# A change to a kernel

A Trainium2 kernel in raw Bass. Each change is traced through the code before it is run; then its result is given, and at the end why.

## The inputs

From the reference program:

~~~python
kernel_name = 'mk_decoder_preln_d4_seqx_r8_9ecb3f'
~~~

The reference program's inputs, by name, type and shape:

~~~text
x: float32 [32, 128, 128]
ctx_768: float32 [32, 120, 96]
mask_BxS2_bk0: bool [32, 120]
mask_BxS_bf1: bool [32, 128]
mask_BxS2_bf1: bool [32, 120]
L0_attn_in_proj: float32 [128, 64]
L0_attn_out_proj: float32 [64, 128]
L0_attn_frequencies: float32 [64]
L0_attn_decays: float32 [64]
L0_attn_ss_W: float32 [128, 128]
L0_attn_ss_b: float32 [128]
L0_attn_gate_W: float32 [128, 128]
L0_attn_gate_b: float32 [128]
L0_attn_fin_W: float32 [128, 128]
L0_attn_fin_b: float32 [128]
L0_xattn_Wq: float32 [128, 128]
L0_xattn_bq: float32 [128]
L0_xattn_Wk: float32 [96, 128]
L0_xattn_bk: float32 [128]
L0_xattn_Wv: float32 [96, 128]
L0_xattn_bv: float32 [128]
L0_xattn_Wo: float32 [128, 128]
L0_xattn_bo: float32 [128]
L0_xattn_ln_gamma: float32 [128]
L0_xattn_ln_beta: float32 [128]
L0_ffn_router_w: float32 [8, 128]
L0_ffn_w_gate: float32 [8, 128, 512]
L0_ffn_w_up: float32 [8, 128, 512]
L0_ffn_w_down: float32 [8, 512, 128]
L1_attn_Wproj: float32 [128, 384]
L1_attn_bproj: float32 [384]
L1_attn_W0: float32 [8, 8]
L1_attn_ln_g: float32 [8]
L1_attn_ln_b: float32 [8]
L1_attn_gn_g: float32 [128]
L1_attn_gn_b: float32 [128]
L1_attn_Wout: float32 [128, 128]
L1_attn_bout: float32 [128]
L1_xattn_ln_x_g: float32 [96]
L1_xattn_ln_x_b: float32 [96]
L1_xattn_ln_l_g: float32 [128]
L1_xattn_ln_l_b: float32 [128]
L1_xattn_qn_g: float32 [64]
L1_xattn_kn_g: float32 [64]
L1_xattn_Wq: float32 [128, 128]
L1_xattn_Wkv: float32 [256, 96]
L1_xattn_Wlkv: float32 [256, 128]
L1_xattn_Wo: float32 [128, 128]
L1_xattn_bo: float32 [128]
L1_ffn_gate_w: float32 [64, 128]
L1_ffn_gate_b: float32 [64]
L1_ffn_w1: float32 [64, 88, 128]
L1_ffn_w2: float32 [64, 128, 88]
L1_ffn_w3: float32 [64, 88, 128]
L1_ffn_ws1: float32 [176, 128]
L1_ffn_ws2: float32 [128, 176]
L1_ffn_ws3: float32 [176, 128]
L2_attn_W_qkv: float32 [384, 128]
L2_attn_W_out: float32 [128, 128]
L2_attn_b_out: float32 [128]
L2_xattn_Wq: float32 [128, 128]
L2_xattn_Wk: float32 [96, 128]
L2_xattn_Wv: float32 [96, 128]
L2_xattn_W_film_in: float32 [128, 256]
L2_xattn_b_film_in: float32 [256]
L2_xattn_W_film_out: float32 [128, 256]
L2_xattn_b_film_out: float32 [256]
L2_xattn_g_norm_in: float32 [128]
L2_xattn_b_norm_in: float32 [128]
L2_xattn_g_norm_out: float32 [128]
L2_xattn_b_norm_out: float32 [128]
L2_xattn_g_ffn: float32 [128]
L2_xattn_b_ffn: float32 [128]
L2_xattn_W1: float32 [128, 512]
L2_xattn_b1: float32 [512]
L2_xattn_W2: float32 [512, 128]
L2_xattn_b2: float32 [128]
L2_xattn_log_dt: float32 [128]
L2_xattn_A_re: float32 [128, 64]
L2_xattn_A_im: float32 [128, 64]
L2_xattn_C_re: float32 [128, 64]
L2_xattn_C_im: float32 [128, 64]
L2_xattn_D_skip: float32 [128]
L2_xattn_mod_gate: float32 []
L2_ffn_router_w: float32 [8, 128]
L2_ffn_actor_w1: float32 [50, 128]
L2_ffn_actor_b1: float32 [50]
L2_ffn_actor_w2: float32 [6, 50]
L2_ffn_actor_b2: float32 [6]
L2_ffn_gate_w: float32 [8, 336, 128]
L2_ffn_up_w: float32 [8, 336, 128]
L2_ffn_down_w: float32 [8, 128, 336]
L3_attn_gamma: float32 [128]
L3_attn_w_qkv: float32 [128, 3072]
L3_attn_w_out: float32 [1024, 128]
L3_xattn_q_w: float32 [128, 128]
L3_xattn_q_b: float32 [128]
L3_xattn_kv_w: float32 [96, 256]
L3_xattn_kv_b: float32 [256]
L3_xattn_proj_w: float32 [128, 128]
L3_xattn_proj_b: float32 [128]
L3_ffn_W_up: float32 [512, 128]
L3_ffn_W_down: float32 [128, 512]
L3_ffn_W_q: float32 [512, 128]
L3_ffn_keys: float32 [4, 64, 2, 64]
L3_ffn_down_embed: float32 [512, 128]
L3_ffn_up_embed: float32 [512, 128]
~~~

## The kernel

This version passes the check below. Parts that the changes do not touch are left out, as marked.

~~~python
from collections import namedtuple
from contextlib import ExitStack, contextmanager
import numpy as np
import concourse.bass as bass
from concourse import mybir
F32 = mybir.dt.float32
BF16 = mybir.dt.bfloat16
I32 = mybir.dt.int32
U8 = mybir.dt.uint8
U32 = mybir.dt.uint32
ALU = mybir.AluOpType
ACT = mybir.ActivationFunctionType
AX = mybir.AxisListType
NB, S, D = 32, 128, 128
SC, DC = 120, 96
P = 128
# ... lines 17 to 40 left out
        def sb(name, shape, dt=F32):
            return ctx.enter_context(nc.sbuf_tensor(f"{label}_{name}", shape, dt))
        def ps(name, shape, dt=F32):
            return ctx.enter_context(nc.psum_tensor(f"{label}_{name}", shape, dt))
# ... lines 45 to 106 left out
PER = 4
def skewed(eng, depth, n=NB, per=PER):
# ... lines 109 to 113 left out
        return lambda lag: [(i * per + (head + k - lag), (k - lag) % per)]
    for t in range(head):
        yield fixed(t)
    with eng.Fori(0, loops) as i:
        for k in range(per):
            yield running(i, k)
    for t in range(head + loops * per, n + depth):
        yield fixed(t)
def halved(eng, depth, n=2 * NB, per=PER):
    head = -(-depth // per) * per
    loops = (n - head) // per
    def fixed(t):
        return lambda lag: [((t - lag) // 2, (t - lag) % 2, t - lag, (t - lag) % per)] if 0 <= t - lag < n else []
    def running(i, k):
        return lambda lag: [(i * (per // 2) + (head + k - lag) // 2, (k - lag) % 2, i * per + (head + k - lag), (k - lag) % per)]
    for t in range(head):
        yield fixed(t)
    with eng.Fori(0, loops) as i:
        for k in range(per):
            yield running(i, k)
    for t in range(head + loops * per, n + depth):
        yield fixed(t)
def written_out(depth, n=NB, per=PER):
    def fixed(t):
        return lambda lag: [(t - lag, (t - lag) % per)] if 0 <= t - lag < n else []
    for t in range(n + depth):
        yield fixed(t)
# ... lines 141 to 146 stand in the diff
        ins.then_inc(self.sem, 1)
        return self.n
    def need(self, n):
        self.eng.wait_ge(self.sem, n)
def turns_removed(dve, chain, arg, n):
    chain(dve.tensor_scalar(n, arg, float(1 / (2 * np.pi)), ROUND, ALU.mult, ALU.add))
    chain(dve.tensor_scalar(n, n, ROUND, None, ALU.subtract))
    for part in TWO_PI:
        chain(dve.scalar_tensor_tensor(out=arg, in0=n, scalar=-part, in1=arg, op0=ALU.mult, op1=ALU.add))
    chain(dve.tensor_scalar(arg, arg, 3.1415925, -3.1415925, ALU.min, ALU.max))
def flip_vector(R, dve, s, T):
    E = T.router.shape[1]
    for i in range(NB // 4 // U):
        for u, b, n in held(i):
            if b == 1:
                norm_rest(R, dve, s)
            for r in range(4):
                last = normalised(R, dve, b * 4 + r, T.xhat[:, u, r])
            last.then_inc(s.xhat_ready, 1)
        for u, b, n in held(i):
            dve.wait_ge(s.logits_psum, n)
            dve.tensor_copy(T.logits[:, bass.ds(b * 4, 4), :], T.p_r[:, u, 0:4 * E].rearrange("p (r e) -> p r e", r=4)).then_inc(s.logits_ready, 1)
def flip_tensor(R, pe, s, T):
    E = T.router.shape[1]
    with pe.Fori(0, NB // 4 // U) as i:
        for u, b, n in held(i):
            pe.wait_ge(s.xhat_ready, n)
# ... lines 174 to 317 left out
def l0_attn(nc, R, A):
    NS, GROUP = 64, 32
    kernel_rows = nc.dram_tensor("kernel_rows", (P, 2 * S), F32, kind="Internal").ap()
    with phase(nc, "l0_attn", SSM + "var_ready rstd_ready shift_ready k_in w_in vchain decay_ready phase_ready trig_ready envelope_ready "
# ... lines 322 to 342 left out
        with nc.Block() as block:
# ... lines 344 to 360 left out
            def _(pool):
                roots_first(R, pool, s)
                roots_rest(R, pool, s)
                pool.wait_ge(s.conv_copied, 4)
                with pool.Fori(0, NB // 2 // U) as i:
                    for u, b, n in held(i):
                        pool.wait_ge(s.xhat_ready, n)
                        pool.tensor_copy(yrow[:, u], pair(y, b)).then_inc(s.y_ready, 1)
# ... lines 369 to 439 left out
            def _(pe):
# ... lines 441 to 446 left out
                with pe.Fori(0, NB // 2 // U) as i:
                    for u, b, n in held(i):
                        pe.wait_ge(s.xhat_ready, n)
                        pe.wait_ge(s.y_ready, n)
                        for k, rows in enumerate((xhat, yrow)):
# ... lines 452 to 472 left out
def l0_xattn(nc, R, A):
    H, HD, SUB = 16, 8, 4
    SCALE = HD ** -0.5
    with phase(nc, "l0_xattn", "var_ready rstd_ready shift_ready w_in ones_set vchain pchain xhat_ready ctx_ready xT_psum xT_ready "
# ... lines 477 to 489 left out
        p_s, p_a, p_c, p_av, p_r = ps("p_s", [P, 4, SUB * P]), ps("p_a", [P, 512]), ps("p_c", [P, 512]), ps("p_av", [P, SUB, P]), ps("p_r", [P, SUB, P])
        with nc.Block() as block:
            @block.sync
            def _(sp):
                load(sp, A, s.w_in, [(wq, "L0_xattn_Wq"), (wo, "L0_xattn_Wo"), (bq, "L0_xattn_bq"), (bo, "L0_xattn_bo"),
                                     (gam, "L0_xattn_ln_gamma"), (bet, "L0_xattn_ln_beta"), (head4, "c_head4")])
                for n, c in (("k", 0), ("v", P)):
                    sp.dma_start(wkv[0:DC, c:c + P], A[f"L0_xattn_W{n}"]).then_inc(s.w_in, DMA)
                    sp.dma_start(wkv[DC:DC + 1, c:c + P], A[f"L0_xattn_b{n}"]).then_inc(s.w_in, DMA)
                sp.wait_ge(s.empty_ready, 2)
                rows = BLOCKS0 // CLEAR0
                for c in range(CLEAR0):
                    sp.dma_start(R.slots0.rearrange("(p a) d -> p a d", p=P)[:, c * rows:(c + 1) * rows], empty[:]).then_inc(s.cleared, DMA)
                sp.wait_ge(s.cleared, CLEAR0 * DMA)
            @block.gpsimd
            def _(pool):
# ... lines 506 to 511 left out
                for t, item in enumerate(skewed(pool, 5)):
# ... lines 513 to 533 left out
            def _(dve):
# ... lines 535 to 541 left out
                for t, item in enumerate(skewed(dve, 5)):
# ... lines 543 to 591 left out
            def _(act):
                act.wait_ge(s.ones_set, 1)
                for item in skewed(act, 5):
# ... lines 595 to 600 left out
                    for b, u in item(3):
                        act.wait_ge(s.powers_ready, b + 1)
                        act.wait_ge(s.scores_psum, b + 1)
                        act.activation(E[0:SC, u % 2, 0:2], p_s[0:SC, 0:2], ACT.Exp, scale=kscale[0:SC, u:u + 1]).then_inc(s.exp_ready, 1)
# ... lines 605 to 612 left out
                    for b, u in item(3):
                        act.activation(E[0:SC, u % 2, 2:4], p_s[0:SC, 2:4], ACT.Exp, scale=kscale[0:SC, u:u + 1]).then_inc(s.exp_ready, 1)
# ... lines 615 to 618 left out
            def _(pe):
                pe.wait_ge(s.w_in, 11 * DMA)
                for item in skewed(pe, 5):
# ... lines 622 to 625 left out
                    for b, u in item(3):
                        pe.wait_ge(s.qT_ready, b + 1)
                        for m in range(SUB):
                            for j in range(4):
                                mm = pe.matmul(p_s[0:SC, j, m * P:(m + 1) * P], kTm[32 * j:32 * j + 32, u, m], qT[32 * j:32 * j + 32, u % 2],
# ... lines 631 to 672 left out
def l0_route(nc, R, A, tab):
    E, REGION = 8, NB * P
    with phase(nc, "l0_route", "var_ready rstd_ready shift_ready w_in vchain xhat_ready xT_psum xT_ready logits_psum top_ready picks_ready "
                   "pair_ready cum_psum cum_taken slot_ready") as (s, sb, ps):
        router, base, first = sb("router", [P, E]), sb("base", [P, E]), sb("first", [P, E])
        lower, lowerb, onesb, dest = sb("lower", [P, P]), sb("lowerb", [P, P], BF16), sb("onesb", [P, P], BF16), sb("dest", [P, NB, 2])
# ... lines 679 to 685 left out
        with nc.Block() as block:
            @block.sync
            def _(sp):
                load(sp, A, s.w_in, [(router, "L0_ffn_router_w"), (lower, "c_before"), (dest, "c_dest2"), (first, "c_first"),
                                     (steps, "c_steps"), (order, "c_order"), (upto, "c_upto")])
            @block.gpsimd
            def _(pool):
                roots_first(R, pool, s)
                roots_rest(R, pool, s)
                last = pool.to_reg(BLOCKS0 * P - 1)
                for b in range(NB):
                    pool.wait_ge(s.slot_ready, b + 1)
                    for k in range(2):
                        pool.indirect_dma_start(R.slots0, bass.IndirectOffsetOnAxis(ap=slot[:, b, k:k + 1], axis=0), x2[:, b % PER, k], None,
                                                bounds_check=last, oob_is_err=False).then_inc(R.sent0[b % PER], DMA)
                for u in range(PER):
                    pool.wait_ge(R.sent0[u], NB // PER * 2 * DMA)
            @block.vector
            def _(dve):
                chain = Steps(dve, s.vchain)
                norm_begin(R, dve, s)
                chain(dve.memset(onesb[:], 1.0))
# ... lines 708 to 711 left out
                for t, item in enumerate(skewed(dve, 6)):
# ... lines 713 to 752 left out
            def _(act):
                act.wait_ge(s.w_in, 7 * DMA)
                for item in skewed(act, 6):
# ... lines 756 to 767 left out
            def _(pe):
                pe.wait_ge(s.w_in, 7 * DMA)
                for item in skewed(pe, 6):
                    for b, u in item(2):
                        pe.wait_ge(s.picks_ready, b + 1)
                        pe.matmul(p_b[:, 0:E], lowerb[:], pb[:, u % 2], start=True, stop=True)
                        pe.matmul(p_b[:, E:2 * E], onesb[:], pb[:, u % 2], start=True, stop=True).then_inc(s.cum_psum, 1)
# ... lines 775 to 783 left out
def l0_experts(nc, R, A, ys, tab):
    E, F, V = 8, 4, 4
    TARGETS = NB * P * 2
    with phase(nc, "l0_experts", "x0 x1 x2 x3 w0 w1 w2 w3 xT_psum+4 xT_ready meta_ready+4 gate_psum up_psum+4 silu_ready h_ready down_in down_psum y_ready") as (s, sb, ps):
# ... lines 788 to 793 left out
        with nc.Block() as block:
            @block.sync
            def _(sp):
                sp.dma_start(down[:], A["L0_ffn_w_down"].rearrange("e p n -> p e n")).then_inc(s.down_in, DMA)
                with sp.Fori(0, TILES0 // V) as i:
                    for u in range(V):
                        j = i * V + u
                        source = sp.value_load(tab[0:1, 0, bass.ds(j, 1)], min_val=0, max_val=E * NB)
                        expert = sp.value_load(tab[0:1, 1, bass.ds(j, 1)], min_val=0, max_val=E - 1)
                        sp.wait_ge(s.xT_psum, j + 1)
                        sp.wait_ge(s.meta_ready, j + 1)
                        sp.dma_start(x[:, u], blocks[bass.ds(source, 1)].rearrange("a p d -> p (a d)")).then_inc(x_in[u], DMA)
                        sp.wait_ge(s.up_psum, j + 1)
                        sp.dma_start(w[:, u], A["L0_ffn_w"][bass.ds(expert, 1)].rearrange("a p n -> p (a n)")).then_inc(w_in[u], DMA)
            @block.gpsimd
            def _(pool):
                last = pool.to_reg(TARGETS - 1)
                for j in range(TILES0):
                    pool.wait_ge(s.y_ready, j + 1)
                    pool.indirect_dma_start(ys, bass.IndirectOffsetOnAxis(ap=to[:, j % V], axis=0), y[:, j % V], None,
                                            bounds_check=last, oob_is_err=False).then_inc(R.stored0[j % V], DMA)
                for v in range(V):
                    pool.wait_ge(R.stored0[v], TILES0 // V * DMA)
            @block.vector
            def _(dve):
                for item in skewed(dve, 6, TILES0):
                    for b, u in item(0):
                        dve.wait_ge(x_in[u], (b - u) * (DMA // V) + DMA)
                        after(dve, R.stored0[u], (b - u) * (DMA // V))
                        dve.tensor_copy(part[:, u], x[:, u, D + 1:D + 2])
                        dve.tensor_copy(to[:, u], x[:, u, D:D + 1]).then_inc(s.meta_ready, 1)
                    for b, u in item(1):
                        dve.wait_ge(s.up_psum, b + (V + 1))
                        dve.wait_ge(s.silu_ready, b + 1)
                        dve.tensor_tensor(h[:, u % 2], sg[:, u % 2], p_u[:, u % 2], ALU.mult).then_inc(s.h_ready, 1)
            @block.scalar
            def _(act):
                act.activation(table[:], R.ones[:, 0:1], ACT.Silu)
                for item in skewed(act, 6, TILES0):
                    for b, u in item(0):
                        act.wait_ge(s.xT_psum, b + (V + 1))
                        act.activation(xT[:, u % 2], p_x[:, 0:P], ACT.Copy).then_inc(s.xT_ready, 1)
                    for b, u in item(1):
                        act.wait_ge(s.gate_psum, b + 1)
                        act.activation(sg[:, u % 2], p_g[:, u % 2], ACT.Silu).then_inc(s.silu_ready, 1)
                    for b, u in item(2):
                        act.wait_ge(s.down_psum, b + 1)
                        act.wait_ge(s.meta_ready, b + (V + 1))
                        act.activation(y[:, u], p_y[:, 0:P], ACT.Copy, scale=part[:, u]).then_inc(s.y_ready, 1)
            @block.tensor
            def _(pe):
                pe.wait_ge(s.down_in, DMA)
                for item in skewed(pe, 6, TILES0):
# ... lines 847 to 865 left out
                                           down[:, bass.ds(expert, 1), f * P:(f + 1) * P].rearrange("p a n -> p (a n)"),
                                           start=(f == 0), stop=(f == F - 1))
                        mm.then_inc(s.down_psum, 1)
def l0_combine(nc, R, A, ys):
    K, V = 2, 4
    with phase(nc, "l0_combine", "vchain got0 got1 got2 got3 got_added") as (s, sb, ps):
        got, total = sb("got", [P, V, G, K * D]), sb("total", [P, G, D])
        got_in = [s.got0, s.got1, s.got2, s.got3]
        rows = ys.rearrange("(b p k) d -> p b (k d)", p=P, k=K)
        with nc.Block() as block:
            @block.sync
            def _(sp):
                for n in range(NG):
                    after(sp, s.got_added, n + 1 - V)
                    sp.dma_start(got[:, n % V], rows[:, n * G:(n + 1) * G]).then_inc(got_in[n % V], DMA)
            @block.vector
            def _(dve):
                chain = Chain(dve, s.vchain)
                for n in range(NG):
                    dve.wait_ge(got_in[n % V], (n // V + 1) * DMA)
                    dve.tensor_tensor(total[:], got[:, n % V, :, 0:D], got[:, n % V, :, D:2 * D], ALU.add).then_inc(s.got_added, 1)
                    dve.wait_ge(s.got_added, n + 1)
                    chain(dve.tensor_tensor(R.x[:, n * G:(n + 1) * G], R.x[:, n * G:(n + 1) * G], total[:], ALU.add))
                    for q in range(G):
                        last = dve.bn_stats(R.bn[:, q], R.x[:, n * G + q])
                    chain(last)
                    for q in range(G):
# ... lines 893 to 898 stand in the diff
        tab = ctx.enter_context(nc.sbuf_tensor("l0_tab", [P, 2, TILES0], U32))
        l0_route(nc, R, A, tab)
        l0_experts(nc, R, A, ys, tab)
        l0_combine(nc, R, A, ys)
PHASES.append(l0_ffn)
def layout_l0_ffn(a):
    spread = lambda v: np.ascontiguousarray(np.broadcast_to(np.asarray(v, np.float32), (P, *np.shape(v))))
    down = a["L0_ffn_w_down"].reshape(8, 4, P, P).transpose(0, 2, 1, 3).reshape(8, P, 512)
    return {
        "L0_ffn_router_w": transposed(a, "L0_ffn_router_w"),
        "L0_ffn_w": np.ascontiguousarray(np.concatenate([a["L0_ffn_w_gate"], a["L0_ffn_w_up"]], 2)), "L0_ffn_w_down": np.ascontiguousarray(down),
        "c_dest2": ((np.arange(NB)[None, :, None] * P + np.arange(P)[:, None, None]) * 2 + np.arange(2)[None, None, :]).astype(np.float32),
        "c_first": spread(np.arange(8) * NB * P), "c_steps": spread(np.arange(NB) * P), "c_order": spread(np.arange(TILES0)),
        "c_upto": spread(np.tril(np.ones((8, 8))))}
LAYOUTS.append(layout_l0_ffn)
def l1_attn(nc, R, A):
    H, HD, SUB = 16, 8, 4
    W = 2 * P
    PAIRS = NB // 2
    with phase(nc, "l1_attn", "var_ready rstd_ready shift_ready w_in blocks_ready composed vchain xhat_ready xT_psum xT_ready kq_psum kq_ready "
                   "proj_psum proj_read scores1_psum keys_ready scores2_psum queries_ready zeros_set sq1_ready var1_ready std1_ready dz1_ready "
                   "step1T_psum step1T_read step1_psum z2_ready sq2_ready var2_ready std2_ready dz2_ready step2T_psum step2T_read step2_psum sums_ready mean_psum centred_ready sq3_ready "
                   "squares_ready sqmean_psum gnvar_ready gnstd_ready ctx_ready ctxT_psum ctxT_ready out_psum out_taken xb_ready") as (s, sb, ps):
        wproj, bproj = sb("wproj", [P, 5 * P]), sb("bproj", [P, 5 * P])
        bparts, bpart, brest, ones3 = sb("bparts", [3, 3 * P], BF16), sb("bpart", [3, 3 * P], BF16), sb("brest", [3, 3 * P]), sb("ones3", [3, P], BF16)
        wT, bqk, bwide = sb("wT", [P, W]), sb("bqk", [P, 2]), sb("bwide", [P, 2, P])
        head4, bhead = sb("head4", [P, SUB]), sb("bhead", [P, 2, SUB])
        wout, bd, bdm, bdc, bout, upper = (sb(n, [P, P]) for n in ("wout", "bd", "bdm", "bdc", "bout", "upper"))
# ... lines 927 to 936 left out
        p_s, p_x, p_y, p_z, p_w = ps("p_s", [P, 4, 512]), ps("p_x", [P, 512]), ps("p_y", [P, 512]), ps("p_z", [P, 512]), ps("p_w", [P, 512])
# ... lines 938 to 949 left out
        scores = p_s[:].rearrange("p j (m t) -> p (j m) t", m=SUB)
        with nc.Block() as block:
            @block.sync
            def _(sp):
                load(sp, A, s.w_in, [(wT, "L1_attn_Wkq_T"), (bqk, "L1_attn_bkq"), (wout, "L1_attn_Wout"), (bd, "L1_attn_W0"),
                                     (bdm, "c_blocks8"), (bout, "L1_attn_bout"), (upper, "c_upper"), (head4, "c_head4"),
                                     (g, "L1_attn_ln_g"), (lnb, "L1_attn_ln_b"), (gng, "L1_attn_gn_g"), (gnb, "L1_attn_gn_b")])
                sp.dma_start(wproj[:, 0:3 * P], A["L1_attn_Wproj"]).then_inc(s.w_in, DMA)
                sp.dma_start(bproj[:, 0:3 * P], A["L1_attn_bproj"]).then_inc(s.w_in, DMA)
            @block.gpsimd
            def _(pool):
                roots_first(R, pool, s)
                roots_rest(R, pool, s)
                pool.wait_ge(s.composed, 2)
                for item in skewed(pool, 4, PAIRS):
                    for b, u in item(3):
                        after(pool, s.out_taken, b)
                        pool.tensor_tensor(side(xb[:]), pair(R.x, b), both(bout), ALU.add).then_inc(s.xb_ready, 1)
            @block.vector
            def _(dve):
# ... lines 970 to 992 left out
                chain(dve.tensor_tensor(bout[:], bout[:], p_z[:, 0:P], ALU.add))
# ... lines 994 to 1025 left out
                for item in skewed(dve, 4, PAIRS):
# ... lines 1027 to 1031 left out
                    for b, u in item(2):
                        dve.wait_ge(s.step1_psum, b + 1)
                        dve.tensor_tensor(z2[:], z[u], p_z[:, 0:W], ALU.subtract).then_inc(s.z2_ready, 1)
# ... lines 1035 to 1079 left out
            def _(act):
                act.wait_ge(s.shift_ready, 1)
                act.wait_ge(s.blocks_ready, 1)
                for item in skewed(act, 4, PAIRS):
# ... lines 1084 to 1116 left out
                            act.activation(proj[:, u, :, r], p_y[:, 0:3 * P].rearrange("p (c n) -> p c n", n=P), ACT.Copy).then_inc(s.proj_read, 1)
                        act.wait_ge(s.proj_read, b * 2 + 2)
                        act.activation(sq1[:], z[u], ACT.Square).then_inc(s.sq1_ready, 1)
                    for b, u in item(1):
                        act.wait_ge(s.step1T_psum, b + 1)
                        act.activation(sT1[:], p_z[:, 0:W], ACT.Copy).then_inc(s.step1T_read, 1)
                    for b, u in item(3):
                        act.wait_ge(s.gnvar_ready, b + 1)
                        act.activation(st3[:, 1], st3[:, 0], ACT.Sqrt).then_inc(s.gnstd_ready, 1)
                    for b, u in item(2):
                        act.wait_ge(s.step2T_psum, b + 1)
                        act.activation(sT2[:], p_w[:, 0:W], ACT.Copy).then_inc(s.step2T_read, 1)
            @block.tensor
            def _(pe):
                def scored(u, r, c):
                    for j in range(4):
                        rows = slice(32 * j, 32 * j + 32)
                        mm = pe.matmul(p_s[:, j], kT[rows, u % 2, r * P:(r + 1) * P], kqTm[rows, u % 2, c, r].rearrange("p m t -> p (m t)"), start=True, stop=True)
                    return mm
                def applied(out, a, dz):
                    for r in range(2):
                        for m in range(SUB):
                            for j in range(4):
                                mm = pe.matmul(out[32 * j:32 * j + 32, r * P:(r + 1) * P], dz[:, 4 * r + j, SUB * m:SUB * (m + 1)].rearrange("p n e -> p (n e)"),
                                               a[:, r, SUB * j + m], start=(m == 0), stop=(m == SUB - 1))
                    return mm
                def rows_of(out, sT):
# ... lines 1144 to 1157 stand in the diff
                            mm = pe.transpose(p_x[:, r * P:(r + 1) * P], xhat[:, r * P:(r + 1) * P], R.ident[:])
                        mm.then_inc(s.xT_psum, 1)
                    for b, u in item(0):
                        pe.wait_ge(s.xT_ready, b + 1)
                        after(pe, s.proj_read, b * 2)
                        pe.matmul(p_y[:, 0:W], wproj[:, P:W], xT[:], start=True, stop=True)
                        pe.matmul(p_y[:, W:2 * W], wproj[:, 0:P], xT[:], start=True, stop=True).then_inc(s.kq_psum, 1)
                    for b, u in item(4):
                        pe.wait_ge(s.ctx_ready, b + 1)
                        for r in range(2):
                            mm = pe.transpose(p_x[:, W + r * P:W + (r + 1) * P], qw[u][:, r * P:(r + 1) * P], R.ident[:])
                        mm.then_inc(s.ctxT_psum, 1)
                    for b, u in item(3):
                        pe.wait_ge(s.sums_ready, b + 1)
                        pe.matmul(p_w[:, W:W + 2 * H], R.ones[:], gs[:, 0], start=True, stop=True).then_inc(s.mean_psum, 1)
                    for b, u in item(1):
                        pe.wait_ge(s.keys_ready, b * 2 + 2)
                        scored(u, 0, 1).then_inc(s.scores2_psum, 1)
                    for b, u in item(4):
                        pe.wait_ge(s.ctxT_ready, b + 1)
                        for r in range(2):
                            mm = pe.matmul(p_x[:, r * P:(r + 1) * P], cT[:, r * P:(r + 1) * P], wout[:], start=True, stop=True)
                        mm.then_inc(s.out_psum, 1)
                    for b, u in item(0):
                        pe.wait_ge(s.kq_ready, b + 1)
                        for r in range(2):
                            if r == 1:
                                pe.wait_ge(s.proj_read, b * 2 + 1)
                            pe.matmul(p_y[:, 0:3 * P], xT[:, r * P:(r + 1) * P], wproj[:, W:5 * P], start=True, stop=False)
                            pe.matmul(p_y[:, 0:3 * P], ones3[:], bparts[:], start=False, stop=True).then_inc(s.proj_psum, 1)
                    for b, u in item(1):
                        pe.wait_ge(s.dz1_ready, b + 1)
                        applied(p_z, keys, dz1[:, u % 2]).then_inc(s.step1T_psum, 1)
# ... lines 1191 to 1196 left out
                    for b, u in item(1):
                        pe.wait_ge(s.step1T_read, b + 1)
                        rows_of(p_z, sT1).then_inc(s.step1_psum, 1)
# ... lines 1200 to 1215 left out
    W, b = a["L1_attn_Wproj"], a["L1_attn_bproj"]
# ... lines 1217 to 1228 left out
def l1_xattn(nc, R, A, xb, ys, xTall):
# ... lines 1230 to 1232 left out
    with phase(nc, "l1_xattn", "var_ready rstd_ready var2_ready rstd2_ready w_in set_ready gammas_ready vchain pchain ctxvar_ready ctxrstd_ready z_ready "
# ... lines 1234 to 1240 left out
        ctxt, m4, mneg, onesb = sb("ctxt", [SC, NB, DC]), sb("m4", [1, NB, SC // 4], U32), sb("mneg", [1, NB, SC], BF16), sb("onesb", [1, P], BF16)
# ... lines 1242 to 1258 left out
        p_s, p_e, p_o = ps("p_s", [P, H, 512]), ps("p_e", [P, 4, P]), ps("p_o", [P, 512])
        with nc.Block() as block:
# ... lines 1261 to 1278 left out
            def _(pool):
# ... lines 1280 to 1286 left out
                for t, item in enumerate(written_out(9)):
# ... lines 1288 to 1318 left out
            def _(dve):
# ... lines 1320 to 1323 left out
                chain(dve.memset(onesb[:], 1.0))
# ... lines 1325 to 1347 left out
                for t, item in enumerate(skewed(dve, 9)):
# ... lines 1349 to 1396 left out
                    for b, u in item(3):
                        dve.wait_ge(s.scores_psum, b + 1)
                        chain(dve.tensor_reduce(nm[:], p_s[:, :, 0:K], AX.X, ALU.max, negate=True))
# ... lines 1400 to 1429 left out
            def _(act):
# ... lines 1431 to 1433 left out
                for item in skewed(act, 9):
# ... lines 1435 to 1448 left out
                    for b, u in item(3):
                        act.wait_ge(s.shift_ready, b + 1)
                        for h in range(H):
                            e = act.activation(E[:, h], p_s[:, h, 0:K], ACT.Exp, bias=nb[:, h:h + 1], scale=rms[:, u, h:h + 1])
# ... lines 1453 to 1480 left out
            def _(pe):
                pe.wait_ge(s.w_in, 16 * DMA)
                pe.wait_ge(s.gammas_ready, 1)
                for t, item in enumerate(skewed(pe, 9)):
# ... lines 1485 to 1506 left out
                    for b, u in item(3):
                        pe.wait_ge(s.qkT_ready, b + 1)
                        for h in range(H):
                            e = slice(h * HD, (h + 1) * HD)
                            pe.matmul(p_s[:, h, 0:K], qT[e], kT[e], start=True, stop=False, skip_group_check=True)
                        for h in range(H):
                            mm = pe.matmul(p_s[:, h, P:K], onesb[:], row(mneg, b), start=False, stop=True, skip_group_check=True)
# ... lines 1514 to 1674 left out
            def _(sp):
                for n in range(NP):
                    after(sp, s.xT_psum, n + 1 - V)
                    after(sp, s.meta_ready, n + 1 - V)
                    sp.dma_start(x[:, n % V], xs[n]).then_inc(x_in[n % V], DMA)
                    after(sp, s.hid_psum, n + 1 - V)
                    sp.dma_start(w13[:, n % V], A["L1_ffn_w13"][n]).then_inc(up_in[n % V], DMA)
                    after(sp, s.y_psum, n + 1 - V)
                    sp.dma_start(w2[:, n % V], A["L1_ffn_w2"][n]).then_inc(down_in[n % V], DMA)
            @block.gpsimd
            def _(pool):
                last = pool.to_reg(TARGETS - 1)
                for n in range(NP):
                    pool.wait_ge(s.y_ready, n + 1)
                    pool.indirect_dma_start(ys, bass.IndirectOffsetOnAxis(ap=to[:, n % V], axis=0), y[:, n % V], None,
                                            bounds_check=last, oob_is_err=False).then_inc(R.stored[n % V], DMA)
                for v in range(V):
                    pool.wait_ge(R.stored[v], NP // V * DMA)
# ... lines 1693 to 1708 left out
            def _(dve):
                for item in written_out(1, NP, V):
                    for n, u in item(1):
                        dve.wait_ge(s.silu_ready, n + 1)
                        after(dve, s.y_psum, n - 1)
                        dve.tensor_tensor(h[:, n % 2], sg[:, n % 2], p_h[0:FP, n % 2, P:2 * P], ALU.mult).then_inc(s.h_ready, 1)
                    for n, u in item(0):
                        dve.wait_ge(x_in[u], (n // V + 1) * DMA)
                        after(dve, R.stored[u], n // V * DMA)
                        dve.tensor_copy(part[:, u], x[:, u, D + 1:D + 2])
                        dve.tensor_copy(to[:, u], x[:, u, D:D + 1]).then_inc(s.meta_ready, 1)
# ... lines 1720 to 1744 left out
def l1_out(nc, R, A, ys, xTall):
    K, V, FC, FP, SPLIT, eps = 6, 4, 2, 88, 3, 1e-6
    PAIRS, W, M = NB // 2, 2 * P, P + 1
    with phase(nc, "l1_out", "w_in got0 got1 got2 got3 vchain pchain gate_psum up_psum silu_ready h_ready got_added down_psum x_added var_ready rstd_ready shift_ready "
# ... lines 1749 to 1761 left out
        with nc.Block() as block:
            @block.sync
            def _(sp):
                for tile, name in ((wg, "L1_ffn_ws1"), (wu, "L1_ffn_ws3"), (wd, "L1_ffn_ws2")):
                    sp.dma_start(tile[:], A[name][0:1].rearrange("a p n -> p (a n)")).then_inc(s.w_in, DMA)
                load(sp, A, s.w_in, [(wqkv, "L2_attn_W_qkv"), (wout, "L2_attn_W_out"), (bout, "L2_attn_b_out")])
                for n in range(PAIRS):
                    after(sp, s.got_added, n + 1 - V)
                    after(sp, s.down_psum, n + 1 - V)
                    sp.dma_start(got[:, n % V].rearrange("p r k d -> p r (k d)"), rows[:, n * 2:n * 2 + 2]).then_inc(got_in[n % V], DMA)
            @block.gpsimd
            def _(pool):
                chain = Chain(pool, s.pchain)
                pool.wait_ge(s.w_in, 6 * DMA)
                for item in written_out(4, PAIRS):
# ... lines 1777 to 1790 left out
            def _(dve):
                chain = Chain(dve, s.vchain)
                for item in written_out(4, PAIRS):
# ... lines 1794 to 1831 left out
            def _(act):
                for item in written_out(4, PAIRS):
# ... lines 1834 to 1857 left out
            def _(pe):
                pe.wait_ge(s.w_in, 6 * DMA)
                for item in written_out(4, PAIRS):
# ... lines 1861 to 1926 left out
        def sb(name, shape):
            return ctx.enter_context(nc.sbuf_tensor(f"xattn_{name}", shape, F32))
# ... lines 1929 to 1934 left out
def l2_film(nc, R, A, toep, xin, film, M):
    H, TOP, HD = 4, 32, 32
    with phase(nc, "l2_film", "toeplitz_in mix_in var_ready rstd_ready shift_ready var2_ready rstd2_ready turned_psum scales_ready w_in vchain set_ready ctx_ready xhat_ready xT_psum xT_ready "
# ... lines 1938 to 1943 left out
        m4, mneg, onesb = sb("m4", [1, NB, SC // 4], U32), sb("mneg", [1, NB, SC], BF16), sb("onesb", [1, P], BF16)
# ... lines 1945 to 1953 left out
        p_s = ps("p_s", [P, H, 512])
        with nc.Block() as block:
            @block.sync
            def _(sp):
                load(sp, A, s.w_in, [(wq, "L2_xattn_Wq"), (wkv, "L2_xattn_Wkv"), (wf, "L2_xattn_W_film"), (bf, "L2_xattn_b_film"),
                                     (gate, "L2_xattn_mod_gate"), (gam, "L2_xattn_g_norm_in"), (bet, "L2_xattn_b_norm_in"),
                                     (m4, "mask_BxS2_bf1"), (tm4, "mask_BxS_bf1"), (turn, "c_turn")])
                sp.dma_start(toep[:], bass.AP(R.ssm_rows.tensor, 0, [[1, P], [2 * S, P], [1, S]])).then_inc(s.toeplitz_in, DMA)
                load(sp, A, s.mix_in, [(M.w1, "L2_xattn_W1"), (M.w2, "L2_xattn_W2"), (M.b1, "L2_xattn_b1"), (M.b2, "L2_xattn_b2"), (M.gf, "L2_xattn_g_ffn"),
                                       (M.bff, "L2_xattn_b_ffn"), (M.go, "L2_xattn_g_norm_out"), (M.bo, "L2_xattn_b_norm_out")])
                sp.wait_ge(s.toeplitz_in, DMA)
                sp.wait_ge(s.mix_in, 8 * DMA)
            @block.gpsimd
            def _(pool):
                roots_first(R, pool, s)
                for t, item in enumerate(skewed(pool, 3)):
                    if t == 1:
                        roots_rest(R, pool, s)
                    for b, u in item(0):
                        after(pool, s.kqv_psum, b - 1)
                        pool.tensor_copy(cT[:, u % 2], row(R.ctxT, b)[0:DC]).then_inc(s.ctx_ready, 1)
                        if t == 1:
                            pool.wait_ge(s.var2_ready, 1)
                            pool.tensor_tensor(rs2[:], v2[:], R.minus_half[:], ALU.pow).then_inc(s.rstd2_ready, 1)
            @block.vector
            def _(dve):
                chain = Steps(dve, s.vchain)
                norm_begin(R, dve, s)
                dve.tensor_copy(onesb[:], R.ones[0:1, :])
# ... lines 1983 to 2029 left out
                for item in skewed(dve, 3):
# ... lines 2031 to 2055 left out
            def _(act):
# ... lines 2057 to 2060 left out
                for t, item in enumerate(skewed(act, 3)):
# ... lines 2062 to 2100 left out
                    for b, u in item(0):
                        act.wait_ge(s.scores_psum, b + 1)
                        act.activation(sc[:, u % 2], p_s[:, :, 0:SC], ACT.Copy).then_inc(s.sc_ready, 1)
# ... lines 2104 to 2107 left out
            def _(pe):
# ... lines 2109 to 2113 left out
                for item in skewed(pe, 3):
# ... lines 2115 to 2124 left out
                    for b, u in item(0):
# ... lines 2126 to 2132 left out
                        for h in range(H):
                            pe.matmul(p_s[:, h, 0:SC], onesb[:], row(mneg, b), start=True, stop=False, skip_group_check=True)
# ... lines 2135 to 2146 left out
                    for b, u in item(0):
                        pe.wait_ge(s.kqv_ready, b + 1)
                        for h in range(H):
                            d = slice(h * HD, (h + 1) * HD)
                            mm = pe.matmul(p_s[:, h, 0:SC], kq[d, SC:SC + P], kq[d, 0:SC], start=False, stop=True, skip_group_check=True)
# ... lines 2152 to 2155 left out
def l2_mix(nc, R, A, toep, xin, film, M):
    GROUP, FC, PAIRS = 32, 4, NB // 2
    with phase(nc, "l2_mix", "vchain rows_psum rows_copied conv_psum conv_copied weights_ready bias_psum bias_ready xhat_ready xt_ready var1_ready rstd1_ready offset_ready h_ready hT_psum hT_ready "
# ... lines 2159 to 2167 left out
        with nc.Block() as block:
            @block.gpsimd
            def _(pool):
                for item in skewed(pool, 3, PAIRS):
                    for b, u in item(0):
                        pool.wait_ge(s.xhat_ready, b + 1)
                        pool.tensor_tensor(pair(R.x, b), pair(R.x, b), both(M.bo), ALU.add).then_inc(s.xb_ready, 1)
                        pool.wait_ge(s.var1_ready, b + 1)
                        pool.tensor_tensor(rs[:, u % 2], rs[:, u % 2], R.minus_half[:, 0:2], ALU.pow).then_inc(s.rstd1_ready, 1)
                    for b, u in item(2):
                        pool.wait_ge(s.var2_ready, b + 1)
                        pool.tensor_tensor(rs2[:, u % 2], rs2[:, u % 2], R.minus_half[:, 0:2], ALU.pow).then_inc(s.rstd2_ready, 1)
            @block.vector
            def _(dve):
# ... lines 2182 to 2198 left out
                for item in skewed(dve, 3, PAIRS):
# ... lines 2200 to 2232 left out
            def _(act):
# ... lines 2234 to 2238 left out
                for item in skewed(act, 3, PAIRS):
# ... lines 2240 to 2256 left out
            def _(pe):
# ... lines 2258 to 2263 left out
                for item in skewed(pe, 3, PAIRS):
# ... lines 2265 to 2299 left out
def l2_ffn(nc, R, A):
    E, AH, LOW, K, I = 8, 50, 64, 6, 336
# ... lines 2302 to 2306 left out
    with phase(nc, "l2_ffn", "var_ready rstd_ready shift_ready vchain w_in xhat_ready xT_psum xT_ready zeroed pre_psum ah_ready al_psum al_ready max_ready exps_ready experts_in shares_ready turned_psum turned_ready rows_out "
# ... lines 2308 to 2321 left out
        with nc.Block() as block:
# ... lines 2323 to 2338 left out
            def _(pool):
                roots_first(R, pool, s)
                roots_rest(R, pool, s)
            @block.vector
            def _(dve):
# ... lines 2344 to 2404 left out
                for item in skewed(dve, 1, NG, 2):
# ... lines 2406 to 2423 left out
            def _(act):
# ... lines 2425 to 2438 left out
                for item in skewed(act, 1, NG, 2):
# ... lines 2440 to 2446 left out
            def _(pe):
# ... lines 2448 to 2479 left out
                for t, item in enumerate(skewed(pe, 1, NG, 2)):
# ... lines 2481 to 2508 left out
def l3_attn(nc, R, A):
    HD, NH, HALF = 64, 16, 8
    HC = HALF * HD // P
    with phase(nc, "l3_attn", "var_ready rstd_ready shift_ready w_in vchain squares_ready rms_ready mask_ready xhat_ready xT_psum xT_ready v_psum v_ready "
# ... lines 2513 to 2520 left out
        p_s, p_e, p_x, p_y = ps("p_s", [P, 2, 2, 512]), ps("p_e", [P, HALF, P]), ps("p_x", [P, 512]), ps("p_y", [P, 512])
        with nc.Block() as block:
            @block.sync
            def _(sp):
                load(sp, A, s.w_in, [(wqkv, "L3_attn_w_qkv"), (wout, "L3_attn_w_out"), (gam, "L3_attn_gamma")])
            @block.gpsimd
            def _(pool):
                roots_first(R, pool, s)
                pool.wait_ge(s.squares_ready, 1)
                pool.tensor_tensor(ssq[:, 0:FIRST], ssq[:, 0:FIRST], R.minus_half[:, 0:FIRST], ALU.pow).then_inc(s.rms_ready, 1)
                roots_rest(R, pool, s)
                pool.wait_ge(s.squares_ready, 2)
                pool.tensor_tensor(ssq[:, FIRST:], ssq[:, FIRST:], R.minus_half[:, FIRST:], ALU.pow).then_inc(s.rms_ready, 1)
            @block.vector
            def _(dve):
# ... lines 2536 to 2552 left out
                for k, item in enumerate(halved(dve, 5)):
# ... lines 2554 to 2564 left out
                    for b, hf, n, u in item(3):
                        dve.wait_ge(s.scores_psum, n + 1)
                        dve.tensor_reduce(nm[:, u % 2], p_s[:, u % 2].rearrange("p a (h t) -> p (a h) t", t=P), AX.X, ALU.max,
# ... lines 2568 to 2593 left out
            def _(act):
                act.wait_ge(s.w_in, 3 * DMA)
                for item in halved(act, 5):
# ... lines 2597 to 2602 left out
                    for odd in range(2):
                        for b, hf, n, u in item(3):
                            act.wait_ge(s.max_ready, n + 1)
                            for c in range(HC):
                                h = odd * HC + c
                                e = act.activation(E[:, u % 2, h], p_s[:, u % 2, odd, c * P:(c + 1) * P], ACT.Exp,
# ... lines 2609 to 2616 left out
            def _(pe):
# ... lines 2618 to 2624 left out
                for item in halved(pe, 5):
# ... lines 2626 to 2639 left out
                    for b, hf, n, u in item(3):
                        pe.wait_ge(s.q_ready, n + 1)
                        pe.wait_ge(s.k_ready, n + 1)
                        for odd in range(2):
                            pe.matmul(p_s[:, u % 2, odd], identb[:], maskb[:].rearrange("p h t -> p (h t)"), start=True, stop=False,
                                      skip_group_check=True)
                        for c in range(HC):
                            for odd in range(2):
                                f = slice(odd * HD, (odd + 1) * HD)
                                mm = pe.matmul(p_s[:, u % 2, odd, c * P:(c + 1) * P], qT[f, u % 2, c], kT[f, u % 2, c], start=False, stop=True,
# ... lines 2650 to 2680 left out
def l3_xattn(nc, R, A):
    H, HD, SUB = 16, 8, 4
    with phase(nc, "l3_xattn", "var_ready rstd_ready shift_ready w_in ones_set vchain xhat_ready ctx_ready xT_psum xT_ready kT_psum kT_ready vq_psum qT_ready va_ready "
# ... lines 2684 to 2693 left out
        p_s, p_a, p_c, p_av, p_r = ps("p_s", [P, 4, SUB * P]), ps("p_a", [P, 512]), ps("p_c", [P, 512]), ps("p_av", [P, SUB, P]), ps("p_r", [P, SUB, P])
        with nc.Block() as block:
            @block.sync
            def _(sp):
                load(sp, A, s.w_in, [(wq, "L3_xattn_q_w"), (wo, "L3_xattn_proj_w"), (bq, "L3_xattn_q_b"), (bo, "L3_xattn_proj_b"),
                                     (head4, "c_head4"), (slot4, "c_slot4")])
                sp.dma_start(wkv[0:DC], A["L3_xattn_kv_w"]).then_inc(s.w_in, DMA)
                sp.dma_start(wkv[DC:DC + 1], A["L3_xattn_kv_b"]).then_inc(s.w_in, DMA)
            @block.gpsimd
            def _(pool):
                roots_first(R, pool, s)
                pool.wait_ge(s.w_in, 8 * DMA)
                for t, item in enumerate(skewed(pool, 4)):
                    if t == 2:
                        roots_rest(R, pool, s)
                    for b, u in item(0):
                        after(pool, s.kT_psum, b - 1)
                        pool.tensor_copy(cT[:, u % 2], row(R.ctxT, b)).then_inc(s.ctx_ready, 1)
                    for b, u in item(3):
                        after(pool, s.out_taken, b - 1)
                        pool.tensor_tensor(xb[:, u % 2], row(R.x, b), bo[:], ALU.add).then_inc(s.xb_ready, 1)
            @block.vector
            def _(dve):
# ... lines 2717 to 2725 left out
                for t, item in enumerate(skewed(dve, 4)):
# ... lines 2727 to 2729 left out
                    for b, u in item(2):
                        dve.wait_ge(s.scores_psum, b + 1)
                        dve.tensor_reduce(nm[:].rearrange("p (j r) -> p j r", j=4)[:, :, 0:SUB],
                                          p_s[:, :, 0:SUB * SC].rearrange("p j (m k) -> p j m k", m=SUB), AX.X, ALU.max, negate=True).then_inc(s.max_ready, 1)
# ... lines 2734 to 2762 left out
            def _(act):
                act.wait_ge(s.w_in, 8 * DMA)
                act.wait_ge(s.ones_set, 1)
                for item in skewed(act, 4):
# ... lines 2767 to 2781 left out
                    for b, u in item(2):
                        act.wait_ge(s.shifted_psum, b + 1)
                        act.activation(E[0:SC], p_s[0:SC], ACT.Exp).then_inc(s.exp_ready, 1)
            @block.tensor
            def _(pe):
                pe.wait_ge(s.w_in, 8 * DMA)
                for item in skewed(pe, 4):
                    for b, u in item(2):
# ... lines 2790 to 2792 left out
                        for j in range(4):
                            rows = slice(32 * j, 32 * j + 32)
                            mm = pe.matmul(p_s[:, j, 0:SUB * SC], qT[rows, u % 2], kTm[rows, u % 2].rearrange("p m k -> p (m k)"), start=True, stop=True)
# ... lines 2796 to 2817 left out
                    for b, u in item(2):
                        pe.wait_ge(s.max_ready, b + 1)
                        pe.transpose(p_c[:, P:256], nm[:], R.ident[:]).then_inc(s.maxT_psum, 1)
                        for m in range(SUB):
                            for j in range(4):
                                rows = slice(32 * j, 32 * j + 32)
                                pe.matmul(p_s[0:SC, j, m * P:(m + 1) * P], kTm[rows, u % 2, m], qT[rows, u % 2], start=(m == 0), stop=False)
                    for b, u in item(2):
                        pe.wait_ge(s.shift_spread, b + 1)
                        for m in range(SUB):
                            for j in range(4):
                                rows = slice(32 * j, 32 * j + 32)
                                mm = pe.matmul(p_s[0:SC, j, m * P:(m + 1) * P], pick[rows, m], nmT[rows], start=False, stop=(m == SUB - 1))
# ... lines 2831 to 2846 left out
def l3_ffn(nc, R, A):
    H, NK, K, NE, HF = 4, 64, 8, 512, 4
    NG_, NC = H * NE, H * 2 * K * K
    W, PAIRS, PER2, PER_W = 2 * P, NB // 2, 2, 4
    with phase(nc, "l3_ffn", "var_ready rstd_ready shift_ready w_in vchain xhat_ready xT_psum xT_ready q_psum q_ready sim_psum sums_ready cut_ready exp_ready "
# ... lines 2852 to 2863 left out
        with nc.Block() as block:
            @block.sync
            def _(sp):
                load(sp, A, s.w_in, [(wq, "L3_ffn_W_q"), (keys, "L3_ffn_keys"), (down, "L3_ffn_down_embed"), (up, "L3_ffn_up_embed"),
                                     (wup, "L3_ffn_W_up"), (wdn, "L3_ffn_W_down")])
            @block.gpsimd
            def _(pool):
                roots_first(R, pool, s)
                roots_rest(R, pool, s)
            @block.vector
            def _(dve):
# ... lines 2875 to 2883 left out
                for item in skewed(dve, 3, PAIRS, PER_W):
# ... lines 2885 to 2935 left out
            def _(act):
# ... lines 2937 to 2951 left out
                for t, item in enumerate(skewed(act, 3, PAIRS, PER_W)):
# ... lines 2953 to 2993 left out
            def _(pe):
# ... lines 2995 to 3016 left out
                for item in skewed(pe, 3, PAIRS, PER_W):
# ... lines 3018 to 3053 left out
                        chosen(b, 0)
                        dense(b, v, 1)
                        chosen(b, 1).then_inc(s.out_psum, 1)
PHASES.append(l3_ffn)
def layout_l3_ffn(a):
    keys = np.zeros((4, 2, 64, 2, 64), np.float32)
    for c in range(4):
        for j in range(2):
            keys[c, j, :, j] = a["L3_ffn_keys"][2 * (c % 2) + j, :, c // 2].T
    chunks = lambda w: np.ascontiguousarray(w.reshape(4, P, P).transpose(1, 0, 2))
    return {
        "L3_ffn_W_q": transposed(a, "L3_ffn_W_q"), "L3_ffn_keys": chunks(keys.reshape(4, P, P)),
        "L3_ffn_down_embed": transposed(a, "L3_ffn_down_embed"), "L3_ffn_up_embed": chunks(a["L3_ffn_up_embed"]),
        "L3_ffn_W_up": transposed(a, "L3_ffn_W_up"), "L3_ffn_W_down": chunks(transposed(a, "L3_ffn_W_down"))}
LAYOUTS.append(layout_l3_ffn)
def decoder(nc, A, out):
    with ExitStack() as ctx:
        def sb(name, shape, dt=F32):
            return ctx.enter_context(nc.sbuf_tensor(name, shape, dt))
        R = Named()
        R.x = sb("x", [P, NB, D])
        R.stats = sb("stats", [P, NB, 2])
        R.vareps = sb("vareps", [P, NB])
        R.rstd = sb("rstd", [P, NB])
        R.shift = sb("shift", [P, NB])
        R.minus_half = sb("minus_half", [P, NB])
        R.bn = sb("bn", [P, 8, 6])
# ... lines 3081 to 3086 stand in the diff
        R.cap = sb("cap", [P, P])
        R.ssm_rows = nc.dram_tensor("ssm_rows", (P, 2 * S), F32, kind="Internal").ap()
        R.share_rows = nc.dram_tensor("share_rows", (8 * NB * P,), F32, kind="Internal").ap()
        R.scattered = [ctx.enter_context(nc.semaphore(f"scattered{u}")) for u in range(PER)]
        R.slots0 = nc.dram_tensor("slots0_in", (BLOCKS0 * P, D + 2), F32, kind="Internal").ap()
        R.sent0 = [ctx.enter_context(nc.semaphore(f"sent0_{u}")) for u in range(4)]
        R.stored0 = [ctx.enter_context(nc.semaphore(f"stored0_{u}")) for u in range(4)]
        R.stored = [ctx.enter_context(nc.semaphore(f"stored{u}")) for u in range(4)]
        with phase(nc, "load", "x_in consts_in fills_done row_done vchain") as (s, _, _):
            with nc.Block() as block:
                @block.sync
                def _(sp):
                    sp.dma_start(R.x[:], A["x"]).then_inc(s.x_in, DMA)
                    sp.dma_start(R.ctxT[0:DC], A["ctx_768"]).then_inc(s.consts_in, DMA)
                    sp.dma_start(R.ident[:], A["c_ident"]).then_inc(s.consts_in, DMA)
                    sp.dma_start(R.causal[:], A["c_causal"]).then_inc(s.consts_in, DMA)
                    sp.dma_start(R.head8[:], A["c_head8"]).then_inc(s.consts_in, DMA)
                    sp.wait_ge(s.consts_in, 4 * DMA)
# ... lines 3105 to 3110 stand in the diff
                    dve.memset(R.ctxT[DC:DC + 1], 1.0)
                    dve.wait_ge(s.x_in, DMA)
                    all_row_stats(R, dve, Chain(dve, s.vchain))
        for p in PHASES:
            p(nc, R, A)
        with phase(nc, "store", "stored") as (s, _, _):
            with nc.Block() as block:
                @block.sync
                def _(sp):
                    sp.dma_start(out, R.x[:]).then_inc(s.stored, DMA)
                    sp.wait_ge(s.stored, DMA)
def constants():
    return {
        "c_ident": np.eye(P, dtype=np.float32),
        "c_causal": np.where(np.arange(P)[None, :] <= np.arange(P)[:, None], 0.0, -3e38).astype(np.float32),
        "c_head8": (np.arange(P)[:, None] // 8 == np.arange(16)[None, :]).astype(np.float32),
    }
def laid_out(a):
    out = {"x": transposed(a, "x", 1, 0, 2), "ctx_768": transposed(a, "ctx_768", 2, 0, 1)}
    for layout in LAYOUTS:
        out.update(layout(a))
    return out
def kernel(**inputs):
    import concourse.bacc as _bacc
    from concourse.bass_utils import run_bass_kernel_spmd as _run
    arrays = laid_out({k: np.asarray(v) for k, v in inputs.items()})
    arrays.update(constants())
# ... lines 3138 to 3144 left out
~~~

## The check

Each version is built for the chip and then run in the instruction-level simulator with its race detector on. The run must end, and the outputs must be finite and agree with the reference within bounds. A version can fail by a data race, a semaphore race, a deadlock, NaN or inf, wrong values, a read of memory that it has not written, or a refusal by the build. The simulator fills memory that was never written with NaN and refuses most reads of bytes that still belong to an earlier tile.

## Change 1, to the kernel above

~~~diff
--- before.py
+++ after.py
@@ -141,6 +141,9 @@
 def after(eng, sem, count):
     if not isinstance(count, int) or count > 0:
         eng.wait_ge(sem, count)
+def kept_warm(R, pe, bank, n):
+    for _ in range(n):
+        pe.matmul(bank, R.onesb[:], R.onesb[:].unsqueeze(1).broadcast_to((P, 2, P)), start=True, stop=True)
 class Steps(Chain):
     def mark(self, ins):
         self.n += 1
@@ -893,6 +896,9 @@
                         last = dve.bn_aggr(R.aggr[:, q], R.bn[:, q])
                     chain(last)
                     dve.tensor_copy(R.stats[:, n * G:(n + 1) * G], R.aggr[:, 0:G])
+            @block.tensor
+            def _(pe):
+                kept_warm(R, pe, ps("p_ones", [P, 2 * P])[:], 100)
 def l0_ffn(nc, R, A):
     ys = nc.dram_tensor("shares0_out", (NB * P * 2, D), F32, kind="Internal").ap()
     with ExitStack() as ctx:
@@ -1144,14 +1150,18 @@
                     for r in range(2):
                         mm = pe.transpose(out[:, r * P:(r + 1) * P], sT[:, r * P:(r + 1) * P], R.ident[:])
                     return mm
+                kept_warm(R, pe, p_z[:, W:2 * W], 45)
                 pe.wait_ge(s.w_in, 14 * DMA)
                 pe.wait_ge(s.blocks_ready, 1)
                 for c, blocks in enumerate((bdc, bd)):
                     pe.matmul(p_w[:, c * P:(c + 1) * P], wT[:, c * P:(c + 1) * P], blocks[:], start=True, stop=True)
                     pe.matmul(p_w[:, W + c * P:W + (c + 1) * P], bwide[:, c], blocks[:], start=True, stop=True)
                 pe.matmul(p_z[:, 0:P], gnb[:], wout[:], start=True, stop=True).then_inc(s.composed, 1)
+                kept_warm(R, pe, p_z[:, W:2 * W], 20)
                 pe.wait_ge(s.composed, 2)
-                for item in skewed(pe, 4, PAIRS):
+                for t, item in enumerate(skewed(pe, 4, PAIRS)):
+                    if t == 1:
+                        kept_warm(R, pe, p_z[:, W:2 * W], 20)
                     for b, u in item(0):
                         pe.wait_ge(s.xhat_ready, b + 1)
                         for r in range(2):
@@ -3081,6 +3091,7 @@
         R.aggr = sb("aggr", [P, 8, 2])
         R.ident = sb("ident", [P, P])
         R.ones = sb("ones", [P, P])
+        R.onesb = sb("onesb", [P, P], BF16)
         R.ctxT = sb("ctxT", [DC + 1, NB, SC])
         R.causal = sb("causal", [P, P])
         R.head8 = sb("head8", [P, 16])
@@ -3105,6 +3116,7 @@
                 @block.gpsimd
                 def _(pool):
                     pool.memset(R.ones[:], 1.0)
+                    pool.memset(R.onesb[:], 1.0)
                     pool.memset(R.minus_half[:], -0.5).then_inc(s.fills_done, 1)
                 @block.vector
                 def _(dve):
~~~

### Trace

1. The hunks in order.
 - Hunk 1 adds `kept_warm`: n bf16 matmuls `R.onesb` x broadcast `R.onesb`, 256 fp32 columns, `start=True, stop=True`, no wait and no increment.
 - Hunk 2 gives l0_combine a tensor queue with 100 such matmuls into a new PSUM tensor `p_ones` [P, 256].
 - Hunk 3 (l1_attn, tensor queue) puts 45 into `p_z[:, W:2 * W]` before the weight wait, 20 after the `composed` increment, and 20 at t == 1 of the loop.
 - Hunk 4 allocates `R.onesb` [P, P] BF16.
 - Hunk 5 memsets it on gpsimd in the load phase.

2. Hunk 1, operand legality. The stationary operand is 128 x 128 bf16. The moving operand is (P, 2, P), 256 columns with a repeat step of 0 on the middle dimension. The output is 256 fp32, which is 1 KiB, inside one 2 KiB bank and under 512 columns. Both inputs are bf16 in SBUF and the output is fp32 in PSUM. Does the 3-D moving shape against a 2-D output matter? The element counts agree at 256 per partition, and passing lines already flatten multi-dimension operands. No illegal operand shows.

3. Hunks 4 and 5, who writes `R.onesb`. `pool.memset(R.onesb[:], 1.0)` stands between the memset of `R.ones` and that of `R.minus_half`, which increments `fills_done`. The first reader is the tensor queue of l0_combine, several phases and Blocks later. Could the read overtake the memset? `R.ones` is written by the same queue without an increment of its own and is read by later phases; the memset of `onesb` sits in the same place, in the load phase's Block, and that Block ends long before l0_combine. The bytes are 1.0 in all 128 partitions, so no NaN comes from there. Growth in SBUF is 256 bytes per partition. The name "onesb" has no phase label, while the others are "l0_route_onesb", "l1_xattn_onesb" and "l2_film_onesb", so there is no clash.

4. Hunk 2, l0_combine. `p_ones` is the only PSUM tensor printed for that phase: one bank. No engine reads it. The vector queue works on SBUF tensors `got`, `total`, `R.x` and `R.bn`. Does PE share anything writable? It only reads `R.onesb`. All 100 writes come from one engine in order, each with `start=True`. This closes. `phase` yields `ps`, and the call inside the block body occurs while its context is open.

5. Hunk 3, the first 45 matmuls. They write columns 256 to 511 of `p_z`. The bank is a fresh phase tensor, `p_z` being [P, 512] fp32 = 2 KiB, so the whole bank is one tensor. Does any engine read `p_z` yet? The printed readers are `chain(dve.tensor_tensor(bout[:], bout[:], p_z[:, 0:P], ALU.add))`, which consumes the product `gnb` x `wout` written later by PE, then `z2` (`p_z[:, 0:W]` after `step1_psum`) and `sT1` (after `step1T_psum`). None can precede the PE writes they consume. This place closes.

6. Hunk 3, the 20 after `composed`. The PE queue reads: `pe.matmul(p_z[:, 0:P], gnb[:], wout[:], ...).then_inc(s.composed, 1)`, then 20 matmuls into `p_z[:, 256:512]`, then `pe.wait_ge(s.composed, 2)`.
 - When the product completes, `composed` becomes 1. That is PE's only printed increment of it in the phase.
 - The value 2 must come from another queue. Its consumer `pool.wait_ge(s.composed, 2)` leads to a read of `bout`, so the second increment stands for the finished compositions, the `bout` addition among them.
 - The vector line that adds `p_z[:, 0:P]` into `bout` therefore runs between 1 and 2. The exact wait above it is left out, but it must follow the product's completion, whose only signal is `composed` = 1.

7. Question: can the 20 matmuls run while that vector line reads `p_z`? Between the increment to 1 and `wait_ge(composed, 2)` PE has nothing to wait on; it issues all 20 directly. At 256 columns each, cold, they take about 213 ns apiece, some 4 us in all. The vector queue, released at 1, reads `p_z[:, 0:128]` in that window. The bytes differ: columns 0 to 127 against 256 to 511. The bank does not: both are in `p_z`'s single 2 KiB bank, and both span all four quadrants. The Trainium skill's PSUM page says a TensorE write and a VectorE read on one bank and quadrant at the same time raise `PSUM_COLLISION`, disjoint columns included, with wrong reader data. No semaphore puts the 20 matmuls after the read: the wait that would do so, `composed` 2, comes after them in the queue.

8. Do the data bytes matter too? `start=True` clears written-bits of the bank but not data, so columns 0 to 127 keep the product; the value itself is not overwritten. The fault is the unordered bank access only. Earlier the PE queue went straight from the product to `wait_ge(s.composed, 2)`, so PE was quiet during the read.

9. Hunk 3, the 20 at t == 1. `skewed` has depth 4 and per 4, so head = 4 and t = 1 is a single unrolled trip. At t = 0 only `item(0)` yields, which writes `p_x`, `p_y` and `p_s`. `p_z` is next used by `applied(p_z, ...)` in `item(1)` at t = 1, after these matmuls on the same queue. The `bout` reader was passed by `composed` >= 2. Its bits are reset again by the `start=(m == 0)` matmuls. This place closes.

10. Weighing: operands, allocation and initialisation hold. The one unordered access is the second `kept_warm` in l1_attn against the vector read of `p_z[:, 0:P]`, same bank, with nothing between. It is met in the preamble on any schedule where vector is released by the first `composed`. Forecast: a race reported as a PSUM bank conflict; what could spare it is a detector that compares bytes only.

Verdict before the run: it fails with a data race (chance of passing: 15 in 100).

### Result

The version failed with a data race.

~~~text
PsumBankConflict: PSUM bank conflict (core 0): DVE READ(l1_attn_p_z) and the earlier PE WRITE(l1_attn_p_z) both use PSUM bank 6, partitions 0-31, and nothing orders them: the earlier instruction is PE instruction #2899 and engine DVE is only synchronized with PE instructions through #2879.
Prior Instruction I-6706 :  PE Matmult out=[dt.float32@l1_attn_p_z_set+256:[[512, 128], [1, 256]]] in=[dt.bfloat16@onesb_set:[[128, 128], [0, 2], [1, 128]], dt.bfloat16@onesb_set:[[128, 128], [1, 128]]] start_tensor_calc=True stop_tensor_calc=True tile_size=(128, 128) tile_position=(0, 0) 
Current Instruction I-5330 : DVE TensorTensor wait:S[l1_attn_vchain]>=10 out=[dt.float32@l1_attn_bout_set:[[128, 128], [1, 128]]] in=[dt.float32@l1_attn_bout_set:[[128, 128], [1, 128]], dt.float32@l1_attn_p_z_set:[[512, 128], [1, 128]]] op=AluOpType.add  update:S[l1_attn_vchain]++1
~~~

## Trying a fix

Step 7 found it. PE #2899 is the last of the 20 `kept_warm` matmuls after the first `composed`; DVE is ordered only through #2879, the `gnb` x `wout` product. I-5330, the `bout` add, shares bank 6 with I-6706. The fillers need a bank without a reader then.

~~~diff
--- before.py
+++ after.py
@@ -1158,5 +1158,5 @@
                     pe.matmul(p_w[:, W + c * P:W + (c + 1) * P], bwide[:, c], blocks[:], start=True, stop=True)
                 pe.matmul(p_z[:, 0:P], gnb[:], wout[:], start=True, stop=True).then_inc(s.composed, 1)
-                kept_warm(R, pe, p_z[:, W:2 * W], 20)
+                kept_warm(R, pe, p_y[:, W:2 * W], 20)
                 pe.wait_ge(s.composed, 2)
                 for t, item in enumerate(skewed(pe, 4, PAIRS)):
~~~

The 20 matmuls keep their place and now write `p_y`, a bank of its own, which the printed PE preamble leaves unused. Its first product comes in `item(0)` with `start=True`, later in the same queue, so its readers are ordered behind both. The 45 earlier matmuls precede the product, and those at t == 1 follow `composed` 2. What remains is a left-out preamble access to `p_y`, which is unlikely, or a later fault hidden until now. Chance of passing: 88 in 100.

The patched version passed the check.

The patch cures the fault: the 20 matmuls stay in place and no longer share a bank with the `bout` read. The run confirms that no left-out preamble access to `p_y` conflicts, a point the forecast had to guess; the patched version was not run on a chip. It adds no wait and gives up no part of the change. The 45 earlier matmuls and the 20 at t == 1 still write `p_z` and passed in the same run, not alone.

## Why change 1 failed

The rule that decides is the Trainium skill's, on its PSUM page: two engines may not use one bank and quadrant at once, even at different columns. Before the change the PE queue went from the product straight to `pe.wait_ge(s.composed, 2)`, so it wrote nothing to `p_z` while DVE read it.

A chip would be harmed when the accesses overlap: the same page gives `PSUM_COLLISION` and mostly wrong data for the reader.

The trace in hindsight. The trace's forecast was right, and step 7 decided it. Step 6 inferred the order of the vector line from left-out waits; the message bears out that nothing orders it against the 20 matmuls. The message also settles step 10's doubt: the checker compares banks, since the columns were disjoint.

Steps 5 and 9 closed the other two places in l1_attn. The patched version leaves both on `p_z` and passes, so the run agrees with them. Step 9's argument still rests on where the second increment of `composed` stands, which is not printed; the pass shows that `composed` reaches 2 and that the 20 matmuls at t == 1 raise no conflict, not which wait orders them behind the `bout` read.

To carry over. When filler matmuls are added to a spare half of a PSUM bank, list every other engine's read or write of that bank, at whatever columns, in the quadrants that the filler writes. Check that each is ordered against the filler, for example by a wait on the PE queue before the filler, not after it, that covers the access, or by a wait of the other engine for a PE increment on the filler's last matmul or a later one, as the `bout` read has for the first 45.
